# A change to a kernel

A Trainium2 kernel in Tile for eight cores. Each change is traced through the code before it is run; then its result is given, and at the end why.

## The inputs

From the reference program:

~~~python
kernel_name = 'mk_metaformer_d1_conv_nchw2048_r4_c02cf1'
_drawn_inputs = setup_float32
def setup_float32(seed: int=0):
    np.random.seed(seed)
    _w = jnp.asarray
    def _rec_inputs():
        import jax
        import jax.numpy as jnp
        _gk = jax.random.key(0)
        x = -0.0002221 + 1 * jax.random.normal(jax.random.fold_in(_gk, 1), (16, 512, 24, 8), jnp.float32)
        return x
    x = _rec_inputs()
    def _L0_conv_setup():
        import jax, jax.numpy as jnp
        from jax import lax
        import numpy as np
        B, C, H, W = (16, 512, 24, 8)
        CR = C // 8
        key = jax.random.key(0)
        k1, k2, k3, k4 = jax.random.split(key, 4)
        x = jax.random.normal(k1, (B, C, H, W), dtype=jnp.float32)
        fc1_w = jax.random.normal(k2, (CR, C), dtype=jnp.float32) * (1.0 / np.sqrt(C))
        fc2_w = jax.random.normal(k3, (C, CR), dtype=jnp.float32) * (1.0 / np.sqrt(CR))
        sa_w = jax.random.normal(k4, (1, 2, 7, 7), dtype=jnp.float32) * 0.1
        return {'x': x, 'fc1_w': fc1_w, 'fc2_w': fc2_w, 'sa_w': sa_w}
    _L0_conv_all = _L0_conv_setup()
    _L0_conv_in = {k: v for k, v in _L0_conv_all.items() if k in ('fc1_w', 'fc2_w', 'sa_w')}
    del _L0_conv_all
    def _L0_ffn_setup():
        import jax, jax.numpy as jnp
        import numpy as np
        EPS = 1e-05
        def _bitlinear(x, w):
            rms = jax.lax.rsqrt(jnp.maximum(jnp.mean(w * w), EPS))
            w_quant = jnp.clip(jnp.round(w * rms), -1.0, 1.0) / rms
            w_quant = jax.lax.stop_gradient(w_quant - w) + w
            scale = 127.0 / jnp.maximum(jnp.max(jnp.abs(x), axis=-1, keepdims=True), EPS)
            x_quant = jnp.clip(jnp.round(x * scale), -128.0, 127.0) / scale
            x_quant = jax.lax.stop_gradient(x_quant - x) + x
            return jnp.einsum('bsd,fd->bsf', x_quant, w_quant)
        key = jax.random.key(0)
        k1, k2, k3 = jax.random.split(key, 3)
        n_embd, d_ff = (512, 2048)
        B, S = (4, 512)
        x = jax.random.normal(k1, (B, S, n_embd), dtype=jnp.float32)
        w1 = jax.random.normal(k2, (d_ff, n_embd), dtype=jnp.float32) * 0.02
        w2 = jax.random.normal(k3, (n_embd, d_ff), dtype=jnp.float32) * 0.02
        return {'x': x, 'w1': w1, 'w2': w2}
    _L0_ffn_all = _L0_ffn_setup()
    _L0_ffn_in = {k: v for k, v in _L0_ffn_all.items() if k in ('w1', 'w2')}
    del _L0_ffn_all
    return {'x': x, 'L0_conv_fc1_w': _L0_conv_in['fc1_w'], 'L0_conv_fc2_w': _L0_conv_in['fc2_w'], 'L0_conv_sa_w': _L0_conv_in['sa_w'], 'L0_ffn_w1': _L0_ffn_in['w1'], 'L0_ffn_w2': _L0_ffn_in['w2']}
def setup_float32(seed=0):
    import zlib
    import numpy as np
    out = dict(_drawn_inputs(seed))
    spreads = {}
    factors = {}
    for name, (base, spread) in spreads.items():
        noise = np.random.default_rng([zlib.crc32(name.encode()), seed]).standard_normal(out[name].shape)
        drawn = base * np.exp(spread * noise) if base else spread * noise
        out[name] = jnp.asarray(drawn.astype(out[name].dtype))
    for name, factor in factors.items():
        out[name] = (out[name] * factor).astype(out[name].dtype)
    return out
def setup_inputs():
    return {k: jnp.asarray(v).astype(jnp.bfloat16) for k, v in setup_float32(0).items()}
~~~

## The kernel

This version passes the check below.

~~~python
import concourse.bass as bass
from concourse import mybir
from concourse.libnrt import (
    PhysicalAddress,
    get_dma_mask_from_physical,
    logical_to_physical_core_id,
)
from concourse.masks import make_identity
F32 = mybir.dt.float32
BF = mybir.dt.bfloat16
FP16 = mybir.dt.float16
ALU = mybir.AluOpType
ACT = mybir.ActivationFunctionType
AX = mybir.AxisListType
MAGIC = 1536.0
MESH = ("core_a", "core_b", "hbm")
PIECES = {0: [(0, 0, 128), (1, 0, 64)], 1: [(1, 64, 128), (2, 0, 128)]}
def input_shard_spec():
    return {
        "x": (MESH, None, None, None),
        "L0_ffn_w1": (MESH, None),
        "L0_ffn_w2": (None, MESH),
    }
def kernel(tc, ins, outs):
    nc = tc.nc
    x, fc1, fc2, saw = ins["x"], ins["L0_conv_fc1_w"], ins["L0_conv_fc2_w"], ins["L0_conv_sa_w"]
    w1, w2 = ins["L0_ffn_w1"], ins["L0_ffn_w2"]
    out = outs[0]
    V, S, T, G, SY = nc.vector, nc.scalar, nc.tensor, nc.gpsimd, nc.sync
    ET = mybir.EngineType
    with (
        tc.sbuf_pool(name="const", bufs=1) as cp,
        tc.tile_pool(name="dram", bufs=1, space=bass.MemoryType.DRAM) as dp,
        tc.psum_pool(name="ps", bufs=1) as pp,
    ):
        def psA(shape, dt, name):
            return pp.tile(shape, dt, tag="A", bufs=4, name=name)
        def psT(shape, dt, name):
            return pp.tile(shape, dt, tag="T", bufs=2, name=name)
        def psM(shape, dt, name):
            return pp.tile(shape, dt, tag="M", bufs=2, name=name)
        def sb(shape, dt, name):
            return cp.tile(shape, dt, name=name, tag=name, bufs=1)
        sumall = [sb([1, 8, 2], F32, f"sumall{k}") for k in range(2)]
        w1all = [sb([128, 8, 4, 128], BF, f"w1all{i}") for i in range(2)]
        w2all = sb([128, 8, 2, 512], BF, "w2all")
        gath = [[sb([128, 4, 384], BF, f"gath{k}{d}") for d in range(2)] for k in range(4)]
        xs = sb([128, 2, 4, 192], BF, "xs")
        xv = x.rearrange("b (p j) h w -> p b j (h w)", j=4)
        w1r = sb([128, 2, 512], BF, "w1r")
        w2r = sb([128, 4, 256], BF, "w2r")
        fc1r = sb([64, 512], BF, "fc1r")
        fc2r = sb([128, 4, 64], BF, "fc2r")
        pad = sb([94, 15], BF, "pad")
        V.memset(pad[:], 0.0)
        SY.dma_start(out=xs[:, 0], in_=xv[:, 0])
        S.dma_start(out=xs[:, 1], in_=xv[:, 1])
        SY.dma_start(out=w1r[:], in_=w1.rearrange("(i p) c -> p i c", i=2))
        for ch in range(2):
            SY.dma_start(out=pad[ch * 47 + 20:ch * 47 + 27, 4:11], in_=saw[0, ch])
        SY.dma_start(out=fc1r[:], in_=fc1[:, :])
        SY.dma_start(out=fc2r[:], in_=fc2.rearrange("(p j) r -> p j r", j=4))
        cc_cm = tc.collective(
            replica_groups=[list(range(8))],
            shared_outs=[*[t[:] for t in sumall], *[t[:] for t in w1all], w2all[:], *[g[:] for p in gath for g in p]], sems=13)
        cc = cc_cm.__enter__()
        ms_cm = tc.manual_schedule(engines={ET.PE, ET.DVE, ET.Activation, ET.Pool})
        ms_cm.__enter__()
        warm = sb([128, 1], F32, "warm")
        V.memset(warm[:], 0.0)
        S.activation(warm[:], warm[:], ACT.Gelu)
        idb = sb([128, 128], BF, "idb")
        make_identity(nc, idb[:])
        ones = sb([128, 128], F32, "ones")
        V.memset(ones[:], 1.0)
        nhalf = sb([128, 1], F32, "nhalf")
        V.memset(nhalf[:], -0.5)
        eps2 = sb([128, 1], F32, "eps2")
        V.memset(eps2[:], 1e-5)
        phalf = sb([128, 1], F32, "phalf")
        V.memset(phalf[:], 0.5)
        idh = sb([128, 128], FP16, "idh")
        make_identity(nc, idh[:])
        idf = sb([128, 128], F32, "idf")
        G.tensor_copy(idf[:], idb[:])
        rev = sb([96, 96], BF, "rev")
        G.memset(rev[:], 0.0)
        G.affine_select(out=rev[:], in_=rev[:], compare_op=ALU.not_equal, fill=1.0,
                        base=-95, pattern=[[1, 96]], channel_multiplier=1)
        sel = sb([128, 3, 2], BF, "sel")
        V.memset(sel[:], 0.0)
        V.memset(sel[:, 0, 0:1], 1.0)
        V.memset(sel[0:64, 1, 0:1], 1.0)
        V.memset(sel[64:128, 1, 1:2], 1.0)
        V.memset(sel[:, 2, 1:2], 1.0)
        NP = 47 * 15
        pd = dp.tile([94, 15], BF, name="pd")
        SY.dma_start(out=pd[:], in_=pad[:])
        SY.dma_start(out=w2r[:], in_=w2.rearrange("(p j) f -> p j f", j=4))
        traw = []
        for hf in range(2):
            t = sb([96, 2, 360], BF, f"thalf{hf}")
            for ch in range(2):
                src = pd[0:1, 0:1]
                src = bass.AP(tensor=src.tensor, offset=src.offset + ch * NP + hf * 12 * 15,
                              ap=[[15, 12], [1, 8], [1, 353]])
                SY.dma_start(out=t[:, ch, 0:353], in_=src)
            traw.append(t)
        nxt = [sb([128, 512], BF, f"nxt{c}") for c in range(3)]
        xn = [sb([128, 512], BF, f"xn{c}") for c in range(3)]
        px, stt, mv, rs1 = {}, {}, {}, {}
        pT = [pp.tile([128, 2, 384], BF, tag="A", bufs=4, name=f"xnT{h}") for h in range(2)]
        def x_transposes(c, psl, v):
            if c not in px:
                px[c] = (psA if c == 2 else psT)([128, 512], BF, "xp")
            for j in range(4):
                T.transpose(px[c][psl, j * 128:(j + 1) * 128], v[:, j, :], idb[:])
        def ln1_bn(c):
            st = stt[c] = sb([128, 6], F32, f"st{c}")
            V.bn_stats(st[:], px[c][:])
        def ln1_aggr(c):
            m = mv[c] = sb([128, 2], F32, f"mv{c}")
            V.bn_aggr(m[:], stt[c][:])
            S.activation(nxt[c][:], px[c][:], ACT.Identity, scale=-1.0, bias=m[:, 0:1])
        def ln1_rs(c):
            m = mv[c]
            ve = sb([128, 1], F32, f"ve{c}")
            V.tensor_scalar(out=ve[:], in0=m[:, 1:2], scalar1=1e-6, scalar2=None, op0=ALU.add)
            rs1[c] = sb([128, 1], F32, f"rs{c}")
            G.tensor_tensor(out=rs1[c][:], in0=ve[:], in1=nhalf[:], op=ALU.pow)
        def ln1_apply(c):
            V.tensor_scalar(out=xn[c][:], in0=nxt[c][:], scalar1=rs1[c][:], scalar2=-1.0, op0=ALU.mult, op1=ALU.mult)
        def ln1_transposes(c):
            for j in range(4):
                T.transpose(pT[j // 2][:, j % 2, c * 128:(c + 1) * 128], xn[c][:, j * 128:(j + 1) * 128], idb[:])
        ssum = sb([128, 4], F32, "ssum")
        mysum = sb([1, 2, 2], F32, "mysum")
        def sumsq(k, i, w):
            junk = sb([128, 512], BF, f"sqw{k}{i}")
            S.activation(junk[:], w, ACT.Square, accum_out=ssum[:, 2 * k + i:2 * k + i + 1])
        def send_sum(k):
            pm = psM([1, 2], F32, "pm_sum")
            T.matmul(pm[:], lhsT=ones[:, 0:1], rhs=ssum[:, 2 * k:2 * k + 2], start=True, stop=True)
            return pm
        def send_sum2(k, pm):
            S.copy(mysum[:, k, :], pm[:])
            inc = cc.remote_dma_broadcast_einops(sumall[k][:], mysum[:, k, :], remote_sem=cc.sems[k],
                                                 repeat="R p f -> S p R f")
            cc.wait_inc(cc.sems[k], inc, acquire=[sumall[k][:]])
        th = [sb([128, 1], F32, f"th{k}") for k in range(2)]
        th2 = [sb([128, 1], F32, f"th2{k}") for k in range(2)]
        def threshold(k):
            pm = psM([128, 16], F32, "pm_bc")
            T.matmul(pm[:], lhsT=ones[0:1, :], rhs=sumall[k][:].rearrange("o r k -> o (r k)"), start=True, stop=True)
            return pm
        ggs = [sb([128, 1], F32, f"gg{k}") for k in range(2)]
        def threshold2(k, pm, step):
            gg = ggs[k]
            if step == 0:
                V.tensor_reduce(gg[:], pm[:], axis=AX.X, op=ALU.add)
                return
            V.tensor_scalar(out=gg[:], in0=gg[:], scalar1=0.25 / (2048 * 512), scalar2=0.25e-5, op0=ALU.mult, op1=ALU.max)
            G.tensor_tensor(out=th[k][:], in0=gg[:], in1=phalf[:], op=ALU.pow)
        def rms_scale(k):
            G.tensor_scalar(out=th2[k][:], in0=th[k][:], scalar1=2.0, scalar2=0.0, op0=ALU.mult, op1=ALU.add)
        def ternary(k, wt, allt, sem, name, E, mid=None, fill=lambda n: None):
            sh = [128, 4, wt.shape[-1]] if k == 0 else list(wt.shape)
            pos = sb(sh, BF, f"wpos{name}")
            neg = sb(sh, BF, f"wneg{name}")
            q = sb(sh, BF, f"wq{name}")
            fill(0)
            E.tensor_scalar(out=pos[:], in0=wt, scalar1=th[k][:], scalar2=None, op0=ALU.is_gt)
            fill(1)
            E.tensor_scalar(out=neg[:], in0=wt, scalar1=-1.0, scalar2=th[k][:], op0=ALU.mult, op1=ALU.is_gt)
            fill(2)
            if mid:
                mid()
            (V if k else G).tensor_tensor(out=q[:], in0=pos[:], in1=neg[:], op=ALU.subtract)
            fl = allt[:].rearrange("p r a b -> p r (a b)")
            inc = cc.remote_dma_broadcast_einops(fl, q[:].rearrange("p a b -> p (a b)"),
                                                 remote_sem=sem, repeat="R p f -> S p R f")
            cc.wait_inc(sem, inc, acquire=[allt[:]])
        thalf = []
        def conv_compact():
            for hf in range(2):
                tcmp = sb([96, 2, 24, 8], BF, f"tcmp{hf}")
                G.tensor_copy(tcmp[:], traw[hf][:].rearrange("p c (h w) -> p c h w", w=15)[:, :, :, 0:8])
                thalf.append(tcmp[:].rearrange("p c h w -> p c (h w)"))
        tz = {}
        TZ = {"A": (0, 0, 0, 128, 0), "B": (0, 0, 128, 64, 0), "C": (1, 64, 0, 64, 64), "D": (1, 0, 64, 128, 64)}
        for name in "ABCD":
            tz[name] = sb([128, 2, 256], BF, f"tz{name}")
            V.memset(tz[name][:, :, 192 * (1 - TZ[name][0]):192 * (1 - TZ[name][0]) + 64], 0.0)
        def toeplitz(name):
            b, prow, t0, nt, c0 = TZ[name]
            pt = psT([128, 2, 192], BF, "tzp")
            for ch in range(2):
                for hf in range(2):
                    T.matmul(
                        pt[prow:prow + nt, ch, 96 * (1 - hf):96 * (1 - hf) + 96],
                        lhsT=thalf[hf][:, ch, t0:t0 + nt], rhs=rev[:], is_transpose=True)
            S.copy(tz[name][prow:prow + nt, :, c0:c0 + 192], pt[prow:prow + nt, :, :])
        x1 = [sb([128, 512], BF, f"x1_{c}") for c in range(3)]
        xc = [sb([128, 512], BF, f"xc{c}") for c in range(3)]
        avf = [sb([128, 1], F32, f"avf{c}") for c in range(3)]
        mean1 = [sb([128, 1], F32, f"mean1{c}") for c in range(3)]
        yy = [sb([128, 512], BF, f"yy_{c}") for c in range(3)]
        xnT = sb([128, 4, 384], BF, "xnT")
        pool = [sb([128, 4, 2], BF, f"pool{b}") for b in range(2)]
        hs = [sb([64, 1], BF, f"hs{b}") for b in range(2)]
        tca = [sb([128, 512], BF, f"tca{b}") for b in range(2)]
        cak2 = [sb([128, 4], BF, f"cak2{b}") for b in range(2)]
        ssb = [sb([128, 2, 2], BF, f"ssb{b}") for b in range(2)]
        tg = [sb([128, 2], F32, f"tg{b}") for b in range(2)]
        pca = {}
        def at_avg(b):
            pv = psM([128, 4], F32, "pm_avg")
            cs = [c for c, _, _ in PIECES[b]]
            for j in range(4):
                for n, c in enumerate(cs):
                    T.matmul(pv[:, j:j + 1], lhsT=xn[c][:, j * 128:(j + 1) * 128], rhs=sel[:, c, b:b + 1],
                             start=(n == 0), stop=(n == len(cs) - 1))
            S.mul(pool[b][:, :, 0], pv[:], 1.0 / 192.0)
        def at_xnT(b):
            bs = slice(b * 192, (b + 1) * 192)
            for h in range(2):
                S.copy(xnT[:, 2 * h:2 * h + 2, bs], pT[h][:, :, bs])
        fold = sb([128, 4, 168], BF, "fold")
        def at_max_fold(b, step):
            o = b * 192
            if step == 0:
                V.tensor_tensor(out=fold[:, :, 0:96], in0=xnT[:, :, o:o + 96], in1=xnT[:, :, o + 96:o + 192], op=ALU.max)
            elif step == 1:
                V.tensor_tensor(out=fold[:, :, 96:144], in0=fold[:, :, 0:48], in1=fold[:, :, 48:96], op=ALU.max)
            elif step == 2:
                V.tensor_tensor(out=fold[:, :, 144:168], in0=fold[:, :, 96:120], in1=fold[:, :, 120:144], op=ALU.max)
            else:
                V.tensor_reduce(pool[b][:, :, 1], fold[:, :, 144:168], axis=AX.X, op=ALU.max)
        pmx = sb([128, 2, 4], BF, "pmx")
        def at_max0(part, h):
            V.tensor_reduce(pmx[:, part, 2 * h:2 * h + 2], pT[h][:, :, 128 * part:128 + 64 * part], axis=AX.X, op=ALU.max)
        def at_max0_join():
            V.tensor_tensor(out=pool[0][:, :, 1], in0=pmx[:, 0, :], in1=pmx[:, 1, :], op=ALU.max)
        def at_fc1(b):
            ph = psM([64, 2], F32, "pm_h")
            for j in range(4):
                T.matmul(ph[:], lhsT=fc1T[:, j, :], rhs=pool[b][:, j, :], start=(j == 0), stop=(j == 3))
            return ph
        def at_relu(b, ph):
            hr = sb([64, 2], F32, f"hr{b}")
            with nc.allow_low_precision(reason="a sum of two values, rounded once for the matmul"):
                S.activation(hr[:], ph[:], ACT.Relu, accum_out=hs[b][:])
        def at_fc2(b):
            pc = pca[b] = psA([128, 512], F32, "pca")
            T.matmul(pc[:], lhsT=hs[b][:].to_broadcast([64, 128]), rhs=fc2T[:], start=True, stop=True)
            pk = psM([128, 4], F32, "pm_col")
            for j in range(4):
                T.matmul(pk[:, j:j + 1], lhsT=fc2T[:, j * 128:(j + 1) * 128], rhs=hs[b][:], start=True, stop=True)
            S.activation(tca[b][:], pc[:], ACT.Tanh, scale=0.5)
            cak = sb([128, 4], F32, f"cak{b}")
            S.activation(cak[:], pk[:], ACT.Tanh, scale=0.5)
            return cak
        def at_gain(b, cak):
            V.tensor_scalar(out=tca[b][:], in0=tca[b][:], scalar1=1.0, scalar2=None, op0=ALU.add)
            V.tensor_scalar(out=cak2[b][:], in0=cak[:], scalar1=0.5 / 512, scalar2=0.5 / 512, op0=ALU.mult, op1=ALU.add)
        def at_mean(b):
            psv = psM([128, 2], F32, "pm_sv")
            if b == 0:
                cols = [(0, 0, 128), (1, 128, 192)]
            else:
                cols = [(0, 128, 256), (1, 256, 384)]
            for n, k0, k1_ in cols:
                for j in range(4):
                    T.matmul(psv[0:k1_ - k0, n:n + 1], lhsT=xnT[:, j, k0:k1_], rhs=cak2[b][:, j:j + 1], start=(j == 0), stop=(j == 3))
            for n, k0, k1_ in cols:
                S.copy(ssb[b][0:k1_ - k0, 0, n:n + 1], psv[0:k1_ - k0, n:n + 1])
            for n, (c, p0, p1) in enumerate(PIECES[b]):
                S.copy(avf[c][p0:p1, :], psv[p0:p1, n:n + 1])
        def at_y(b):
            for n, (c, p0, p1) in enumerate(PIECES[b]):
                V.tensor_tensor_reduce(out=yy[c][p0:p1, :], in0=tca[b][p0:p1, :], in1=xn[c][p0:p1, :], scale=0.5,
                                       scalar=-3.0e38, op0=ALU.mult, op1=ALU.max,
                                       accum_out=ssb[b][p0:p1, 1, n:n + 1])
        def at_conv(b, n):
            pg = psM([128, 1], F32, "pm_g")
            k = 0
            for ch in range(2):
                for pn, (tn, (c, p0, p1)) in enumerate(zip("AB" if b == 0 else "CD", PIECES[b])):
                    T.matmul(pg[:], lhsT=tz[tn][p0:p1, ch, n * 128:(n + 1) * 128],
                             rhs=ssb[b][p0:p1, ch, pn:pn + 1], start=(k == 0), stop=(k == 3))
                    k += 1
            S.activation(tg[b][:, n:n + 1], pg[:], ACT.Tanh, scale=0.5)
        def at_gate(b, n):
            V.tensor_scalar(out=tg[b][:, n:n + 1], in0=tg[b][:, n:n + 1], scalar1=0.5, scalar2=0.5, op0=ALU.mult, op1=ALU.add)
        def at_center(b, n):
            c, p0, p1 = PIECES[b][n]
            V.tensor_scalar(out=yy[c][p0:p1, :], in0=yy[c][p0:p1, :], scalar1=avf[c][p0:p1, :], scalar2=None, op0=ALU.subtract)
        def at_out(b, n):
            c, p0, p1 = PIECES[b][n]
            V.scalar_tensor_tensor(out=xc[c][p0:p1, :], in0=yy[c][p0:p1, :], scalar=tg[b][p0:p1, n:n + 1],
                                   in1=nxt[c][p0:p1, :], op0=ALU.mult, op1=ALU.subtract)
        def at_res(b, n):
            c, p0, p1 = PIECES[b][n]
            G.tensor_scalar(out=mean1[c][p0:p1, :], in0=avf[c][p0:p1, :], scalar1=tg[b][p0:p1, n:n + 1],
                            scalar2=mv[c][p0:p1, 0:1], op0=ALU.mult, op1=ALU.add)
        def residual(c):
            G.tensor_scalar(out=x1[c][:], in0=xc[c][:], scalar1=mean1[c][:], scalar2=None, op0=ALU.add)
        w1v = [w[:].rearrange("p r j f -> p j r f") for w in w1all]
        q1T = [sb([128, 4, 128], BF, f"q1T{c}") for c in range(3)]
        q2T = [sb([128, 16, 128], BF, f"q2T{c}") for c in range(3)]
        k1 = [sb([128, 1], F32, f"k1{c}") for c in range(3)]
        hm = [sb([128, 8], F32, f"hm{c}") for c in range(3)]
        hmj = [sb([128, 4], F32, f"hmj{c}") for c in range(3)]
        k1a = [sb([128, 1], F32, f"k1a{c}") for c in range(3)]
        hh = [sb([128, 2048], BF, f"h{c}") for c in range(3)]
        def norm2(c, fill=lambda n: None):
            am = sb([128, 4], F32, f"am{c}")
            fill(1)
            V.tensor_reduce(am[:, 0:1], xc[c][:], axis=AX.X, op=ALU.max, apply_absolute_value=True)
            fill(2)
            V.tensor_scalar(out=am[:, 1:2], in0=am[:, 0:1], scalar1=1e-5 * (1e-5 ** 0.5), scalar2=1.0 / 127.0,
                            op0=ALU.max, op1=ALU.mult)
            fill(3)
            V.reciprocal(am[:, 2:3], am[:, 1:2])
            q1 = sb([128, 512], FP16, f"q1{c}")
            V.tensor_scalar(out=q1[:], in0=xc[c][:], scalar1=am[:, 2:3], scalar2=MAGIC, op0=ALU.mult, op1=ALU.add)
            return q1, am
        vsum = [sb([128, 2], F32, f"vs{c}") for c in range(3)]
        def norm2_sq(c):
            sqc = sb([128, 512], BF, f"sqc{c}")
            S.activation(sqc[:], xc[c][:], ACT.Square, accum_out=vsum[c][:, 0:1])
            S.activation(vsum[c][:, 1:2], vsum[c][:, 0:1], ACT.Identity, scale=1.0 / 512.0, bias=eps2[:])
        def norm2_rs(c, am):
            vs = vsum[c]
            G.tensor_tensor(out=k1a[c][:], in0=am[:, 1:2], in1=th2[0][:], op=ALU.mult)
            rs = sb([128, 1], F32, f"rs2{c}")
            G.tensor_tensor(out=rs[:], in0=vs[:, 1:2], in1=nhalf[:], op=ALU.pow)
            return rs
        def fc1_transposes():
            pt = psT([128, 4, 64], BF, "fc1p")
            for j in range(4):
                T.transpose(pt[:, j, :], fc1r[:, j:512:4], idb[0:64, 0:64])
            S.copy(fc1T[:], pt[:])
        def fc2_transposes():
            pt = psT([64, 512], BF, "fc2p")
            for j in range(4):
                T.transpose(pt[:, j * 128:(j + 1) * 128], fc2r[:, j, :], idb[:])
            S.copy(fc2T[:], pt[:])
        fc1T = sb([128, 4, 64], BF, "fc1T")
        fc2T = sb([64, 512], BF, "fc2T")
        w1t = sb([128, 4, 256], BF, "w1t")
        w2t = sb([128, 2, 512], BF, "w2t")
        def w1_transposes():
            pt = psT([128, 4, 256], BF, "w1p")
            for j in range(4):
                for i in range(2):
                    T.transpose(pt[:, j, i * 128:(i + 1) * 128], w1r[:, i, j:512:4], idb[:])
            return pt
        def w2_transposes():
            pt = psA([128, 2, 512], BF, "w2p")
            for j in range(4):
                for i in range(2):
                    T.transpose(pt[:, i, j * 128:(j + 1) * 128], w2r[:, j, i * 128:(i + 1) * 128], idb[:])
            return pt
        def q1_transposes(c, q1):
            for h in range(2):
                pq = psT([128, 2, 128], FP16, "q1p")
                for j in range(2):
                    jj = 2 * h + j
                    T.transpose(pq[:, j, :], q1[:, jj * 128:(jj + 1) * 128], idh[:])
                S.activation(q1T[c][:, 2 * h:2 * h + 2, :], pq[:], ACT.Copy, bias=-MAGIC)
        def k1_scale(c, am, rs):
            G.tensor_tensor(out=k1[c][:], in0=k1a[c][:], in1=rs[:], op=ALU.mult)
        def mm1_group(c, n, mid=None):
            pa = psA([128, 512], F32, "pa")
            for j in range(4):
                T.matmul(pa[:], lhsT=q1T[c][:, j, :], rhs=w1v[n // 2][:, j, 4 * (n % 2):4 * (n % 2) + 4, :], start=(j == 0), stop=(j == 3))
                if mid and j in mid:
                    mid[j]()
            S.activation(hh[c][:, n * 512:(n + 1) * 512], pa[:], ACT.Gelu, scale=k1[c][:])
        def hmax(c, n):
            V.tensor_reduce(hm[c][:, n:n + 1], hh[c][:, n * 512:(n + 1) * 512], axis=AX.X, op=ALU.max, apply_absolute_value=True)
        q2 = [sb([128, 2048], FP16, f"q2{c}") for c in range(3)]
        def quant2(c):
            m = hm[c]
            V.tensor_scalar(out=hmj[c][:], in0=m[:, 0:4], scalar1=1.0 / 127.0, scalar2=1e-5 / 127.0,
                            op0=ALU.mult, op1=ALU.max, accum_out=m[:, 5:6])
            V.reciprocal(m[:, 6:7], m[:, 5:6])
            for hf in range(2):
                hs_ = slice(hf * 1024, (hf + 1) * 1024)
                V.tensor_scalar(out=q2[c][:, hs_], in0=hh[c][:, hs_], scalar1=m[:, 6:7], scalar2=MAGIC, op0=ALU.mult, op1=ALU.add)
            G.tensor_tensor(out=m[:, 7:8], in0=m[:, 5:6], in1=th2[1][:], op=ALU.mult)
        def q2_transposes(c, hf, eng):
            pq = psT([128, 8, 128], FP16, "q2p")
            for k in range(8):
                T.transpose(pq[:, k, :], q2[c][:, (hf * 8 + k) * 128:(hf * 8 + k + 1) * 128], idh[:])
            dst = q2T[c][:, hf * 8:hf * 8 + 8, :]
            if eng is S:
                S.activation(dst, pq[:], ACT.Copy, bias=-MAGIC)
            else:
                V.tensor_scalar(out=dst, in0=pq[:], scalar1=-MAGIC, scalar2=None, op0=ALU.add)
        oT = {(b, hf): sb([128, 2, 192], BF, f"oT{b}{hf}") for b in range(2) for hf in range(2)}
        oo = [sb([128, 512], BF, f"o{c}") for c in range(3)]
        ov = out.rearrange("(r b) (p j) h w -> b p r (j h w)", b=2, j=4)
        def send(b, hf, last=False):
            k = 2 * b + hf
            sems = cc.sems[5 + 2 * k:7 + 2 * k]
            src = oT[b, hf][:].rearrange("p j t -> p (j t)")
            dst = ov[b][:, :, hf * 384:(hf + 1) * 384]
            for arm in tc.SwitchCoreId([ET.Pool, ET.SP, *([ET.Activation] if last else [])], n=256):
                node = arm.node_id_4
                rank = arm.logical % 8
                home = arm.logical - rank
                phys = [logical_to_physical_core_id(home + r, node, trn_type="TRN2") for r in range(8)]
                masks = [get_dma_mask_from_physical(p, phys[0]) for p in phys]
                if rank == 0:
                    cc.wait_entry_barrier(synchronizes=[g[:] for g in gath[k]])
                    SY.dma_start(out=dst[:, 0, :], in_=src)
                    for d, first in ((0, 1), (1, 0)):
                        total = sum(bin(m).count("1") for m in masks[4 * d + first:4 * d + 4])
                        cc.wait_inc(sems[d], total, acquire=[gath[k][d][:]])
                        (S if last and d else SY).dma_start(out=dst[:, 4 * d + first:4 * d + 4, :], in_=gath[k][d][:, first:4, :])
                else:
                    pa = PhysicalAddress.from_phys(phys[0], node_id=node)
                    cc.remote_dma(gath[k][rank // 4][:, rank % 4, :], src, remote_sem=sems[rank // 4], pid=pa.pnc,
                                  routing_id=pa.rid, dma_engine_mask=masks[rank])
        def mm2(c, cs_, mid=None):
            po = psA([128, cs_.stop - cs_.start], F32, "po")
            for k in range(16):
                n, rr = k // 4, k % 4
                T.matmul(po[:], lhsT=q2T[c][:, k, :], rhs=w2all[:, 4 * (n % 2) + rr, n // 2, cs_], start=(k == 0), stop=(k == 15))
                if mid and k in mid:
                    mid[k]()
            V.scalar_tensor_tensor(out=oo[c][:, cs_], in0=po[:], scalar=hm[c][:, 7:8], in1=x1[c][:, cs_], op0=ALU.mult, op1=ALU.add)
        x1T = sb([128, 4, 128], BF, "x1T")
        k2b = sb([128, 128], F32, "k2b")
        def last_x1T():
            pq = psT([128, 4, 128], BF, "x1p")
            for j in range(4):
                T.transpose(pq[:, j, :], x1[2][:, j * 128:(j + 1) * 128], idb[:])
            S.copy(x1T[:], pq[:])
        def last_k2():
            pk = psM([128, 128], F32, "pm_k2")
            T.matmul(pk[:], lhsT=hm[2][:, 7:8].to_broadcast([128, 128]), rhs=idf[:], start=True, stop=True)
            S.copy(k2b[:], pk[:])
        def mm2_last(order, mid=None):
            po = {j: psA([128, 128], F32, "poT") for j, _ in order}
            n_done = 0
            for j, half in order:
                for k in range(8 * half, 8 * half + 8):
                    n, rr = k // 4, k % 4
                    T.matmul(po[j][:], lhsT=w2all[:, 4 * (n % 2) + rr, n // 2, j * 128:(j + 1) * 128], rhs=q2T[2][:, k, :],
                             start=(k == 0), stop=(k == 15))
                    if mid and n_done in mid:
                        mid[n_done]()
                    n_done += 1
                if half == 1:
                    tmp = sb([128, 128], F32, f"otmp{j}")
                    V.tensor_tensor(out=tmp[:], in0=po[j][:], in1=k2b[:], op=ALU.mult)
                    V.tensor_tensor(out=oT[1, j // 2][:, j % 2, 64:192], in0=tmp[:], in1=x1T[:, j, :], op=ALU.add)
        def out_half(c, hf):
            pq = psT([128, 2, 128], BF, "op")
            for j in range(2):
                jj = 2 * hf + j
                T.transpose(pq[:, j, :], oo[c][:, jj * 128:(jj + 1) * 128], idb[:])
            if c == 0:
                S.copy(oT[0, hf][:, :, 0:128], pq[:])
            else:
                S.copy(oT[0, hf][:, :, 128:192], pq[:, :, 0:64])
                S.copy(oT[1, hf][:, :, 0:64], pq[:, :, 64:128])
        H0, H1 = slice(0, 256), slice(256, 512)
        x_transposes(0, slice(0, 128), xs[:, 0, :, 0:128])
        x_transposes(1, slice(0, 64), xs[:, 0, :, 128:192])
        ln1_bn(0)
        x_transposes(1, slice(64, 128), xs[:, 1, :, 0:64])
        x_transposes(2, slice(0, 128), xs[:, 1, :, 64:192])
        sumsq(0, 0, w1r[:, 0])
        ln1_aggr(0)
        ln1_rs(0)
        ln1_bn(1)
        sumsq(0, 1, w1r[:, 1])
        ln1_aggr(1)
        ln1_rs(1)
        ln1_apply(0)
        pt = w1_transposes()
        ln1_transposes(0)
        pm = send_sum(0)
        send_sum2(0, pm)
        ln1_apply(1)
        fc1_transposes()
        ln1_transposes(1)
        S.copy(w1t[:, 0:2], pt[:, 0:2])
        for h in range(2):
            at_max0(0, h)
        for h in range(2):
            at_max0(1, h)
        at_max0_join()
        at_avg(0)
        fc2_transposes()
        ph = at_fc1(0)
        ln1_bn(2)
        at_relu(0, ph)
        cak = at_fc2(0)
        pm = threshold(0)
        ln1_aggr(2)
        threshold2(0, pm, 0)
        ln1_rs(2)
        threshold2(0, pm, 1)
        at_xnT(0)
        S.copy(w1t[:, 2:4], pt[:, 2:4])
        conv_compact()
        ln1_apply(2)
        ln1_transposes(2)
        at_gain(0, cak)
        at_mean(0)
        at_y(0)
        toeplitz("A")
        toeplitz("B")
        at_xnT(1)
        at_avg(1)
        at_conv(0, 0)
        at_conv(0, 1)
        sumsq(1, 0, w2r[:, 0:2].rearrange("p i c -> p (i c)"))
        sumsq(1, 1, w2r[:, 2:4].rearrange("p i c -> p (i c)"))
        pm1 = send_sum(1)
        send_sum2(1, pm1)
        pend = {}
        toeplitz("C")
        toeplitz("D")
        at_center(0, 0)
        ternary(0, w1t[:, :, 0:128], w1all[0], cc.sems[2], "1a", V)
        def gate0():
            at_max_fold(1, 3)
            at_gate(0, 0)
            at_out(0, 0)
            pend["ph"] = at_fc1(1)
            pend["t"] = threshold(1)
            at_relu(1, pend["ph"])
        rms_scale(0)
        ternary(0, w1t[:, :, 128:256], w1all[1], cc.sems[3], "1b", V, gate0, lambda n: at_max_fold(1, n))
        cak = at_fc2(1)
        pt = w2_transposes()
        def fill0(n):
            if n == 1:
                threshold2(1, pend["t"], 0)
            elif n == 2:
                threshold2(1, pend["t"], 1)
                rms_scale(1)
        n2 = norm2(0, fill0)
        norm2_sq(0)
        rs = norm2_rs(0, n2[1])
        k1_scale(0, n2[1], rs)
        at_gate(0, 1)
        at_gain(1, cak)
        busy = psM([128, 512], F32, "busy")
        T.matmul(busy[:], lhsT=idb[:], rhs=xn[0][:], start=True, stop=True)
        T.matmul(busy[:, 0:64], lhsT=idb[:], rhs=xn[0][:, 0:64], start=True, stop=True)
        q1_transposes(0, n2[0])
        at_mean(1)
        S.copy(w2t[:, 0], pt[:, 0])
        at_y(1)
        T.matmul(busy[:, 0:320], lhsT=idb[:], rhs=xn[0][:, 0:320], start=True, stop=True)
        at_center(0, 1)
        at_out(0, 1)
        at_res(0, 0)
        at_res(0, 1)
        residual(0)
        S.copy(w2t[:, 1], pt[:, 1])
        mm1_group(0, 0, {0: lambda: at_conv(1, 0), 3: lambda: at_conv(1, 1)})
        at_center(1, 0)
        at_gate(1, 0)
        at_out(1, 0)
        def fill1(n):
            if n == 3:
                at_center(1, 1)
            elif n == 2:
                at_gate(1, 1)
        n2 = norm2(1, fill1)
        norm2_sq(1)
        rs = norm2_rs(1, n2[1])
        k1_scale(1, n2[1], rs)
        mm1_group(0, 1)
        at_out(1, 1)
        def n2_2():
            pend["n2"] = norm2(2)
        ternary(1, w2t[:], w2all, cc.sems[4], "2", V, n2_2)
        mm1_group(0, 2, {3: lambda: q1_transposes(1, n2[0])})
        mm1_group(0, 3)
        n2 = pend["n2"]
        mm1_group(1, 0)
        mm1_group(1, 1)
        q1_transposes(2, n2[0])
        norm2_sq(2)
        rs = norm2_rs(2, n2[1])
        k1_scale(2, n2[1], rs)
        at_res(1, 0)
        at_res(1, 1)
        residual(1)
        residual(2)
        hmax(0, 0)
        hmax(0, 1)
        hmax(0, 2)
        hmax(0, 3)
        quant2(0)
        mm1_group(1, 2)
        mm1_group(1, 3)
        hmax(1, 0)
        hmax(1, 1)
        mm1_group(2, 0)
        hmax(1, 2)
        mm1_group(2, 1, {1: last_x1T})
        hmax(1, 3)
        quant2(1)
        mm1_group(2, 2)
        q2_transposes(0, 0, S)
        hmax(2, 0)
        mm1_group(2, 3)
        q2_transposes(0, 1, S)
        hmax(2, 1)
        hmax(2, 2)
        hmax(2, 3)
        quant2(2)
        mm2(0, H0, {2: lambda: q2_transposes(1, 0, S), 10: lambda: q2_transposes(1, 1, S)})
        mm2(1, H0, {9: lambda: q2_transposes(2, 0, S), 13: lambda: out_half(0, 0)})
        mm2(0, H1, {8: lambda: (out_half(1, 0), send(0, 0))})
        mm2(1, H1, {6: lambda: out_half(0, 1)})
        mm2_last([(0, 0), (1, 0), (0, 1), (1, 1)],
                 {0: lambda: q2_transposes(2, 1, V), 3: lambda: (out_half(1, 1), send(0, 1)), 12: last_k2})
        send(1, 0)
        mm2_last([(2, 0), (2, 1)])
        mm2_last([(3, 0), (3, 1)])
        send(1, 1, True)
        ms_cm.__exit__(None, None, None)
        cc_cm.__exit__(None, None, None)
~~~

## The check

Each version is built for the chip and then run in the instruction-level simulator with its race detector on. The run must end, and the outputs must be finite and agree with the reference within bounds. A version can fail by a data race, a semaphore race, a deadlock, NaN or inf, wrong values, a read of memory that it has not written, or a refusal by the build. The simulator fills memory that was never written with NaN and refuses most reads of bytes that still belong to an earlier tile. Tile gives a tile its slot at its first write; tiles of one tag take their slots in the order in which the code first writes them, while other ready work may be reordered; a deadlock over slots is found when the kernel is built.

## Change 1, to the kernel above

~~~diff
--- before.py
+++ after.py
@@ -55,9 +55,9 @@
         V.memset(pad[:], 0.0)
         SY.dma_start(out=xs[:, 0], in_=xv[:, 0])
         S.dma_start(out=xs[:, 1], in_=xv[:, 1])
+        for ch in range(2):
+            S.dma_start(out=pad[ch * 47 + 20:ch * 47 + 27, 4:11], in_=saw[0, ch])
         SY.dma_start(out=w1r[:], in_=w1.rearrange("(i p) c -> p i c", i=2))
-        for ch in range(2):
-            SY.dma_start(out=pad[ch * 47 + 20:ch * 47 + 27, 4:11], in_=saw[0, ch])
         SY.dma_start(out=fc1r[:], in_=fc1[:, :])
         SY.dma_start(out=fc2r[:], in_=fc2.rearrange("(p j) r -> p j r", j=4))
         cc_cm = tc.collective(
@@ -96,20 +96,18 @@
         NP = 47 * 15
         pd = dp.tile([94, 15], BF, name="pd")
         SY.dma_start(out=pd[:], in_=pad[:])
-        SY.dma_start(out=w2r[:], in_=w2.rearrange("(p j) f -> p j f", j=4))
         traw = []
         for hf in range(2):
             t = sb([96, 2, 360], BF, f"thalf{hf}")
-            for ch in range(2):
-                src = pd[0:1, 0:1]
-                src = bass.AP(tensor=src.tensor, offset=src.offset + ch * NP + hf * 12 * 15,
-                              ap=[[15, 12], [1, 8], [1, 353]])
-                SY.dma_start(out=t[:, ch, 0:353], in_=src)
+            src = pd[0:1, 0:1]
+            src = bass.AP(tensor=src.tensor, offset=src.offset + hf * 12 * 15, ap=[[15, 12], [1, 8], [NP, 2], [1, 353]])
+            SY.dma_start(out=t[:, :, 0:353], in_=src)
             traw.append(t)
+        SY.dma_start(out=w2r[:], in_=w2.rearrange("(p j) f -> p j f", j=4))
         nxt = [sb([128, 512], BF, f"nxt{c}") for c in range(3)]
         xn = [sb([128, 512], BF, f"xn{c}") for c in range(3)]
         px, stt, mv, rs1 = {}, {}, {}, {}
-        pT = [pp.tile([128, 2, 384], BF, tag="A", bufs=4, name=f"xnT{h}") for h in range(2)]
+        pT = [pp.tile([128, 4, n], BF, tag="A", bufs=4, name=f"xnT{n}") for n in (128, 256)]
         def x_transposes(c, psl, v):
             if c not in px:
                 px[c] = (psA if c == 2 else psT)([128, 512], BF, "xp")
@@ -121,7 +119,8 @@
         def ln1_aggr(c):
             m = mv[c] = sb([128, 2], F32, f"mv{c}")
             V.bn_aggr(m[:], stt[c][:])
-            S.activation(nxt[c][:], px[c][:], ACT.Identity, scale=-1.0, bias=m[:, 0:1])
+        def ln1_neg(c):
+            S.activation(nxt[c][:], px[c][:], ACT.Identity, scale=-1.0, bias=mv[c][:, 0:1])
         def ln1_rs(c):
             m = mv[c]
             ve = sb([128, 1], F32, f"ve{c}")
@@ -129,10 +128,14 @@
             rs1[c] = sb([128, 1], F32, f"rs{c}")
             G.tensor_tensor(out=rs1[c][:], in0=ve[:], in1=nhalf[:], op=ALU.pow)
         def ln1_apply(c):
-            V.tensor_scalar(out=xn[c][:], in0=nxt[c][:], scalar1=rs1[c][:], scalar2=-1.0, op0=ALU.mult, op1=ALU.mult)
+            if c < 2:
+                V.tensor_scalar(out=xn[c][:], in0=px[c][:], scalar1=mv[c][:, 0:1], scalar2=rs1[c][:],
+                                op0=ALU.subtract, op1=ALU.mult)
+            else:
+                V.tensor_scalar(out=xn[c][:], in0=nxt[c][:], scalar1=rs1[c][:], scalar2=-1.0, op0=ALU.mult, op1=ALU.mult)
         def ln1_transposes(c):
             for j in range(4):
-                T.transpose(pT[j // 2][:, j % 2, c * 128:(c + 1) * 128], xn[c][:, j * 128:(j + 1) * 128], idb[:])
+                T.transpose(pT[c > 0][:, j, max(c - 1, 0) * 128:max(c, 1) * 128], xn[c][:, j * 128:(j + 1) * 128], idb[:])
         ssum = sb([128, 4], F32, "ssum")
         mysum = sb([1, 2, 2], F32, "mysum")
         def sumsq(k, i, w):
@@ -163,26 +166,25 @@
             G.tensor_tensor(out=th[k][:], in0=gg[:], in1=phalf[:], op=ALU.pow)
         def rms_scale(k):
             G.tensor_scalar(out=th2[k][:], in0=th[k][:], scalar1=2.0, scalar2=0.0, op0=ALU.mult, op1=ALU.add)
-        def ternary(k, wt, allt, sem, name, E, mid=None, fill=lambda n: None):
+        tern = {}
+        def ternary_cmp(k, wt, name, fill=lambda n: None):
             sh = [128, 4, wt.shape[-1]] if k == 0 else list(wt.shape)
             pos = sb(sh, BF, f"wpos{name}")
             neg = sb(sh, BF, f"wneg{name}")
-            q = sb(sh, BF, f"wq{name}")
+            tern[name] = (pos, neg, sb(sh, BF, f"wq{name}"))
+            V.tensor_scalar(out=pos[:], in0=wt, scalar1=th[k][:], scalar2=None, op0=ALU.is_gt)
             fill(0)
-            E.tensor_scalar(out=pos[:], in0=wt, scalar1=th[k][:], scalar2=None, op0=ALU.is_gt)
+            V.tensor_scalar(out=neg[:], in0=wt, scalar1=-1.0, scalar2=th[k][:], op0=ALU.mult, op1=ALU.is_gt)
             fill(1)
-            E.tensor_scalar(out=neg[:], in0=wt, scalar1=-1.0, scalar2=th[k][:], op0=ALU.mult, op1=ALU.is_gt)
-            fill(2)
-            if mid:
-                mid()
+        def ternary_send(k, allt, sem, name):
+            pos, neg, q = tern[name]
             (V if k else G).tensor_tensor(out=q[:], in0=pos[:], in1=neg[:], op=ALU.subtract)
             fl = allt[:].rearrange("p r a b -> p r (a b)")
             inc = cc.remote_dma_broadcast_einops(fl, q[:].rearrange("p a b -> p (a b)"),
                                                  remote_sem=sem, repeat="R p f -> S p R f")
             cc.wait_inc(sem, inc, acquire=[allt[:]])
         thalf = []
-        def conv_compact():
-            for hf in range(2):
+        def conv_compact(hf):
                 tcmp = sb([96, 2, 24, 8], BF, f"tcmp{hf}")
                 G.tensor_copy(tcmp[:], traw[hf][:].rearrange("p c (h w) -> p c h w", w=15)[:, :, :, 0:8])
                 thalf.append(tcmp[:].rearrange("p c h w -> p c (h w)"))
@@ -222,9 +224,8 @@
                              start=(n == 0), stop=(n == len(cs) - 1))
             S.mul(pool[b][:, :, 0], pv[:], 1.0 / 192.0)
         def at_xnT(b):
-            bs = slice(b * 192, (b + 1) * 192)
-            for h in range(2):
-                S.copy(xnT[:, 2 * h:2 * h + 2, bs], pT[h][:, :, bs])
+            for p, t0, t1 in (((0, 0, 128), (1, 128, 192)) if b == 0 else ((1, 192, 384),)):
+                S.copy(xnT[:, :, t0:t1], pT[p][:, :, t0 - 128 * p:t1 - 128 * p])
         fold = sb([128, 4, 168], BF, "fold")
         def at_max_fold(b, step):
             o = b * 192
@@ -237,8 +238,8 @@
             else:
                 V.tensor_reduce(pool[b][:, :, 1], fold[:, :, 144:168], axis=AX.X, op=ALU.max)
         pmx = sb([128, 2, 4], BF, "pmx")
-        def at_max0(part, h):
-            V.tensor_reduce(pmx[:, part, 2 * h:2 * h + 2], pT[h][:, :, 128 * part:128 + 64 * part], axis=AX.X, op=ALU.max)
+        def at_max0(part):
+            V.tensor_reduce(pmx[:, part, :], pT[part][:, :, 0:128 - 64 * part], axis=AX.X, op=ALU.max)
         def at_max0_join():
             V.tensor_tensor(out=pool[0][:, :, 1], in0=pmx[:, 0, :], in1=pmx[:, 1, :], op=ALU.max)
         def at_fc1(b):
@@ -351,7 +352,7 @@
         w1t = sb([128, 4, 256], BF, "w1t")
         w2t = sb([128, 2, 512], BF, "w2t")
         def w1_transposes():
-            pt = psT([128, 4, 256], BF, "w1p")
+            pt = psA([128, 4, 256], BF, "w1p")
             for j in range(4):
                 for i in range(2):
                     T.transpose(pt[:, j, i * 128:(i + 1) * 128], w1r[:, i, j:512:4], idb[:])
@@ -475,28 +476,27 @@
         x_transposes(1, slice(64, 128), xs[:, 1, :, 0:64])
         x_transposes(2, slice(0, 128), xs[:, 1, :, 64:192])
         sumsq(0, 0, w1r[:, 0])
+        sumsq(0, 1, w1r[:, 1])
         ln1_aggr(0)
         ln1_rs(0)
         ln1_bn(1)
-        sumsq(0, 1, w1r[:, 1])
         ln1_aggr(1)
+        ln1_neg(0)
         ln1_rs(1)
         ln1_apply(0)
-        pt = w1_transposes()
         ln1_transposes(0)
         pm = send_sum(0)
         send_sum2(0, pm)
         ln1_apply(1)
+        ln1_neg(1)
+        ln1_transposes(1)
         fc1_transposes()
-        ln1_transposes(1)
-        S.copy(w1t[:, 0:2], pt[:, 0:2])
-        for h in range(2):
-            at_max0(0, h)
-        for h in range(2):
-            at_max0(1, h)
+        at_max0(0)
+        at_max0(1)
         at_max0_join()
         at_avg(0)
         fc2_transposes()
+        pt = w1_transposes()
         ph = at_fc1(0)
         ln1_bn(2)
         at_relu(0, ph)
@@ -504,18 +504,24 @@
         pm = threshold(0)
         ln1_aggr(2)
         threshold2(0, pm, 0)
+        conv_compact(0)
+        threshold2(0, pm, 1)
         ln1_rs(2)
-        threshold2(0, pm, 1)
+        conv_compact(1)
+        S.copy(w1t[:, 0:2], pt[:, 0:2])
+        S.copy(w1t[:, 2:4], pt[:, 2:4])
+        ln1_neg(2)
+        ternary_cmp(0, w1t[:, :, 0:128], "1a")
         at_xnT(0)
-        S.copy(w1t[:, 2:4], pt[:, 2:4])
-        conv_compact()
         ln1_apply(2)
-        ln1_transposes(2)
         at_gain(0, cak)
+        ternary_send(0, w1all[0], cc.sems[2], "1a")
         at_mean(0)
         at_y(0)
         toeplitz("A")
         toeplitz("B")
+        at_center(0, 0)
+        ln1_transposes(2)
         at_xnT(1)
         at_avg(1)
         at_conv(0, 0)
@@ -527,17 +533,16 @@
         pend = {}
         toeplitz("C")
         toeplitz("D")
-        at_center(0, 0)
-        ternary(0, w1t[:, :, 0:128], w1all[0], cc.sems[2], "1a", V)
-        def gate0():
-            at_max_fold(1, 3)
-            at_gate(0, 0)
-            at_out(0, 0)
-            pend["ph"] = at_fc1(1)
-            pend["t"] = threshold(1)
-            at_relu(1, pend["ph"])
+        at_max_fold(1, 0)
+        ternary_cmp(0, w1t[:, :, 128:256], "1b", lambda n: at_max_fold(1, n + 1))
+        ternary_send(0, w1all[1], cc.sems[3], "1b")
+        at_max_fold(1, 3)
+        at_gate(0, 0)
+        at_out(0, 0)
+        pend["ph"] = at_fc1(1)
+        pend["t"] = threshold(1)
+        at_relu(1, pend["ph"])
         rms_scale(0)
-        ternary(0, w1t[:, :, 128:256], w1all[1], cc.sems[3], "1b", V, gate0, lambda n: at_max_fold(1, n))
         cak = at_fc2(1)
         pt = w2_transposes()
         def fill0(n):
@@ -581,9 +586,9 @@
         k1_scale(1, n2[1], rs)
         mm1_group(0, 1)
         at_out(1, 1)
-        def n2_2():
-            pend["n2"] = norm2(2)
-        ternary(1, w2t[:], w2all, cc.sems[4], "2", V, n2_2)
+        ternary_cmp(1, w2t[:], "2")
+        pend["n2"] = norm2(2)
+        ternary_send(1, w2all, cc.sems[4], "2")
         mm1_group(0, 2, {3: lambda: q1_transposes(1, n2[0])})
         mm1_group(0, 3)
         n2 = pend["n2"]
~~~

### Trace

1. Hunks in diff order.
- Input loads: the two `pad` loads of `saw` move from `SY` to `S`, ahead of `w1r`.
- `thalf` loads: two DMAs per half become one with a four-dim source; the `w2r` load goes after them.
- `pT`: two tiles of tag "A", now `[128, 4, 128]` for token block 0 and `[128, 4, 256]` for blocks 1 and 2, in place of a split by channel.
- `ln1_aggr` loses its ACT read of `px[c]`, which becomes `ln1_neg(c)`. `ln1_apply` reads `px[c]` directly for c < 2.
- `ln1_transposes`, `at_xnT` and `at_max0` get new indices.
- `ternary` is split into `ternary_cmp` and `ternary_send`; `conv_compact` takes `hf`.
- `w1_transposes` goes from tag "T" (2 slots) to tag "A" (4 slots).
- Main sequence: many calls move, among them `w1_transposes`, the `w1t` copies, `ln1_neg(2)`, `ln1_transposes(2)`, the ternary parts and `rms_scale(0)`.

2. `saw` loads on `S`. `V.memset(pad)` still stands before them and `pd` is still filled from `pad` after them. Tile tracks these read and write dependencies, and a different issuing queue does not change them. Closed by `SY.dma_start(out=pd[:], in_=pad[:])`, which depends on both loads.

3. Is the joint `thalf` source in bounds? `pd` has 94 * 15 = 1410 elements. The largest offset for hf=1 is 180 + 11*15 + 7 + 705 + 352 = 1409, the last element. For hf=0 the first is 0. The source iterates 12*8 = 96 rows, then 2, then 353; the destination `t[:, :, 0:353]` is 96 x 2 x 353. The order matches the old ch order. Columns 353 to 359 stay unwritten. `conv_compact` takes w 0:8 of each 15, so its highest column is 23*15+7 = 352. No unwritten byte is read.

4. `pT` indices. c=0: `pT[0]`, columns 0:128. c=1: `pT[1]`, `max(0,0)*128 : max(1,1)*128` = 0:128. c=2: `pT[1]`, 128:256. `at_max0(0)` reads `pT[0]` 0:128 and `at_max0(1)` reads `pT[1]` 0:64, both after `ln1_transposes(1)`. `at_xnT(0)` reads `pT[0]` 0:128 into tokens 0:128 and `pT[1]` 0:64 into 128:192. `at_xnT(1)` reads `pT[1]` 64:256, after `ln1_transposes(2)`. Bytes per partition: 4*128*2 = 1024 and 4*256*2 = 2048, each within one bank. The values agree with the old layout.

5. `ln1_apply` for c < 2: (px - mean) * rs, with `px[c]` the single PSUM tensor input and two fp32 pointer scalars. That is legal for VectorE and equals -(mean - px)*rs. `ln1_neg` writes `nxt` before `at_out` reads it.

6. Tag "T" early: xp0, xp1, fc1p, fc2p, then the tzp tiles. fc1p needs xp0 or xp1 released. xp0's readers are `ln1_bn(0)`, `ln1_neg(0)` and `ln1_apply(0)`, all earlier in each engine's order. fc2p can take xp1's slot after `ln1_neg(1)`, or fc1p's after the `fc1T` copy. Moving w1p away eases this tag.

7. Tag "A" early, four slots, in order of first write:
- `x_transposes(2)`: xp2, since `(psA if c == 2 else psT)` still stands. First tile.
- `ln1_transposes(0)`: `pT[0]`. Second.
- `ln1_transposes(1)`: `pT[1]`. Third.
- `pt = w1_transposes()`: w1p, now `psA`. Fourth.
- `cak = at_fc2(0)`: `pc = pca[b] = psA([128, 512], F32, "pca")`. Fifth.
Before the change w1p was in "T", so pca was the fourth tile and found a free slot. Can one of the four holders be released before the pca matmul now?

8. The readers of each holder, in the new sequence:
- xp2: `ln1_bn(2)` on VectorE comes before `at_fc2(0)`, but `ln1_neg(2)` on ScalarE comes after both `w1t` copies, which is after `at_fc2(0)`. `ln1_apply(2)` reads `nxt[2]`, so `ln1_neg(2)` is the last reader.
- `pT[0]`: `at_max0(0)` earlier, then the `S.copy` of `at_xnT(0)`, after `ln1_neg(2)`.
- `pT[1]`: `at_max0(1)` earlier, then `at_xnT(0)`, then a write by `ln1_transposes(2)`, then `at_xnT(1)`; still later.
- w1p: `S.copy(w1t[:, 0:2], pt[:, 0:2])` and its partner, after `threshold2(0, pm, 1)`.
All four final releases depend on ScalarE instructions written after `at_fc2(0)`.

9. What does ScalarE run before them? `at_fc2(0)` itself has `S.activation(tca[b][:], pc[:], ACT.Tanh, scale=0.5)`, which reads pca. That ACT instruction needs the pca matmul, and the matmul needs a slot. ScalarE is a strict FIFO, as the Trainium skill states in its PSUM and TensorE pages, so nothing later on that queue passes the tanh. The cycle: pca matmul on PE, slot, `ln1_neg(2)` or the `w1t` copy on ACT, tanh of pca on ACT, pca matmul.

10. Could the scheduler emit `ln1_neg(2)` or the `w1t` copies ahead of the tanh? Their inputs (`mv[2]`, w1p) do not depend on pca, so a free ordering would escape. But the region opens with `tc.manual_schedule(engines={ET.PE, ET.DVE, ET.Activation, ET.Pool})`, which names Activation and PE; the interleaving with `fill` and `mid` hooks is meaningful only if the written order is kept there. Its body is not printed, which leaves some doubt. Under written order the cycle holds on every run, independent of timing.

11. Does the old order confirm the arithmetic? In it `ln1_aggr(2)` carried the ACT read of xp2, also after `at_fc2(0)`, and xp2, `pT[0]`, `pT[1]` and pca made exactly four. The next tile, w2p, came long after xp2's release. The change adds one holder at the tightest point.

12. Tag "M" early: pm_sum, pm_avg, pm_h, pm_col, pm_bc. Each third tile waits on a copy or activation already issued: `send_sum2`, `S.mul`, `at_relu`. Later pm_h and pm_bc are both live at `at_relu(1)`; pm_col then takes pm_h's slot. No cycle.

13. Ternary. `ternary_cmp` "1a" needs `th[0]`, written by `threshold2(0, pm, 1)`, and the `w1t` copies; both stand before it. `ternary_send` finds its tiles under `tern[name]`. For "1b" the fills are fold steps 1 and 2, with step 0 before and step 3 after. `rms_scale(0)` precedes `norm2_rs(0)`, the first user of `th2[0]`. Semaphores 2, 3 and 4 each keep one broadcast and one wait.

14. `at_center(0, 0)` follows `at_y(0)` and `at_mean(0)`; `avf` and `yy` are written. `conv_compact(0)` and `(1)` both precede `toeplitz("A")`. These close.

15. Weighing. Values, bounds and semaphores hold. The fault met first is the fifth tile of tag "A" at `at_fc2(0)`: four slots are held, and every release lies behind an ACT instruction that needs the fifth. It is certain under the written order and would be found when the kernel is built. The forecast is a slot deadlock; the residual chance is that the schedule reorders ScalarE work.

Verdict before the run: it deadlocks (chance of passing: 7 in 100).

### Result

The version deadlocked.

~~~text
concourse.bass_interp.DeadlockException: Deadlock detected!
Tile pca_368 (needed by I-369, InstMatmult from kernel.py::256) is waiting for a slot of tag 'A' of pool 'ps' (bufs=4); all of that tag's slots are held by w1p_350, xnT128_181, xnT256_182, xp_285.
If the tiles on a line above must be live at the same time, raise bufs= for their tag or give some of them another tag.
Core 0, ins I-371, InstMatmult from kernel.py::259 deadlocked waiting for instruction I-369, InstMatmult from kernel.py::256 to start in instruction I-371
Core 0, ins I-372, InstMatmult from kernel.py::259 deadlocked waiting for instruction I-371, InstMatmult from kernel.py::259 to start in instruction I-372
Core 0, ins I-373, InstMatmult from kernel.py::259 deadlocked waiting for instruction I-371, InstMatmult from kernel.py::259 to start in instruction I-373
Core 0, ins I-375, InstActivation from kernel.py::260 deadlocked waiting for instruction I-369, InstMatmult from kernel.py::256 to complete in instruction I-375
Core 0, ins I-377, InstActivation from kernel.py::262 deadlocked waiting for instruction I-372, InstMatmult from kernel.py::259 to complete in instruction I-377
Core 0, ins I-377, InstActivation from kernel.py::262 deadlocked waiting for instruction I-374, InstMatmult from concourse/ker
~~~

## Trying a fix

Steps 7 to 10 found this fault. The four holders w1p_350, xnT128_181, xnT256_182 and xp_285 are step 8's, and I-369 is the pca matmul of `at_fc2(0)`. The line `pt = psA([128, 4, 256], BF, "w1p")` added the fourth. Tag "T" has room at the new call.

~~~diff
--- before.py
+++ after.py
@@ -353,5 +353,5 @@
         w2t = sb([128, 2, 512], BF, "w2t")
         def w1_transposes():
-            pt = psA([128, 4, 256], BF, "w1p")
+            pt = psT([128, 4, 256], BF, "w1p")
             for j in range(4):
                 for i in range(2):
~~~

Tag "A" again starts with xp2, two pT tiles and pca: four tiles for four slots. In tag "T", w1p follows fc1p and fc2p, whose copies on ScalarE wait for nothing later, and both `w1t` copies precede `toeplitz("A")`. Banks stay at 4 + 2 + 2. w1p fills 2048 bytes, one bank. Tag "M" shows no cycle. The remaining risk is a fault hidden behind the deadlock, such as the four-dim `thalf` source. Chance of passing: 88 in 100.

The patched version was refused by the build.

~~~text
ValueError: Unable to balance aps with more than 3 dims for APs thalf0_170 and pd_168 with shapes [96, 2, 1, 353] and [12, 8, 2, 353]; aps [[720, 96], [360, 2], [1, 1], [1, 353]] and [[15, 12], [1, 8], [705, 2], [1, 353]]
Generated at kernel.py:104
ant_traceback:   File "test.py", line 543, in test_kernel
_ret = kernel(tc, ins, outs)
File "kernel.py", line 104, in kernel
SY.dma_start(out=t[:, :, 0:353], in_=src)
I-171:  SP DMACopy wait:S[DMAHW0_88]>=32 wait:S[DMAHW1_88]>=16 out=[sym_ap(thalf0_170)] in=[sym_ap(pd_168)] queue=qSPDynamicHW mode=Copy oob_is_err=True cce_op=AluOpType.bypass single_packet=False ant_dge_precooked=False  update:S[DMAHW1_88]+=16 layer=timed_kernel
~~~

### A second try, on top of the first

The deadlock message is gone and a refusal shows in its place; I-171 is printed with its semaphore waits, so the first cause likely held and hid this one. The balancer takes at most three dims. The change's joint load reads `pd` as [[15, 12], [1, 8], [705, 2], [1, 353]], where 705 is NP = 47 * 15. Nothing merges: 8 steps of 1 do not make 15, 2 steps of 705 do not make 1, and 2 planes of 353 are not contiguous. The destination keeps its 96 partitions as one dim, but the source keeps 12, 8, 2 and 353, which gives four dims. Step 3 checked bounds and order only. A repair has to give each DMA at most three source dims. One load per `ch` drops the NP dim, leaving 12, 8 and 353; splitting the rows instead would need more DMAs. No other printed load was widened.

~~~diff
--- before.py
+++ after.py
@@ -100,7 +100,9 @@
         for hf in range(2):
             t = sb([96, 2, 360], BF, f"thalf{hf}")
-            src = pd[0:1, 0:1]
-            src = bass.AP(tensor=src.tensor, offset=src.offset + hf * 12 * 15, ap=[[15, 12], [1, 8], [NP, 2], [1, 353]])
-            SY.dma_start(out=t[:, :, 0:353], in_=src)
+            for ch in range(2):
+                src = pd[0:1, 0:1]
+                src = bass.AP(tensor=src.tensor, offset=src.offset + ch * NP + hf * 12 * 15,
+                              ap=[[15, 12], [1, 8], [1, 353]])
+                SY.dma_start(out=t[:, ch, 0:353], in_=src)
             traw.append(t)
         SY.dma_start(out=w2r[:], in_=w2.rearrange("(p j) f -> p j f", j=4))
~~~

Each source now has dims 12, 8 and 353, the form that the passing kernel built. The highest offset stays 1409, and both `ch` planes of columns 0 to 352 are written before `conv_compact`. Two more DMAs join the SP queue, and `w2r` still follows them. Tile orders them by their tiles. What remains is a fault seen only in simulation, in the moved sends or the new `pT` layout; the trace's index counts make that unlikely. Chance of passing: 89 in 100.

The patched version passed the check.

The last run passes, in simulation and not on a chip. It confirms that w1p in tag "T" and one `thalf` load per `ch` are enough together; no run tested the second edit alone. The two edits cure both faults. They give up two parts of the change: w1p's move to tag "A", and the joint load. Moving the `w1t` copies ahead of `at_fc2(0)` would also free a slot.

## Why change 1 failed

Two rules decide the case. Under a manual schedule, a tile beyond `bufs` needs a holder whose last use does not stand behind the new tile's own consumer on an engine that the schedule names. This follows from the first message and the written order under `manual_schedule`, which names `Activation`. In the first kernel w1p used tag "T", so `pca` was only the fourth "A" tile and found a free slot.

The second rule hid behind the first: once the source and destination of a DMA are brought to matching dims, at most three may remain. It comes from the refusal. Offsets in bounds and equal element order do not supply it. The first kernel kept to it by issuing one load per `ch`, which held the source at three dims.

On a chip. The build stops while the instructions are being ordered, so no program exists and nothing reaches a chip.

The trace in hindsight. Steps 7 to 9 decided the first result: the fifth "A" tile, and four holders whose last reads follow the tanh on ScalarE. Step 11 is false where it says "The next tile, w2p": after `pca` for b=0, the next "A" tile is the `pca` of `cak = at_fc2(1)`, written before `pt = w2_transposes()`. The forecast does not depend on it. Step 10 rested on the unprinted body of `manual_schedule`; the result settles that doubt, since no ScalarE read was moved ahead of the tanh. Step 3's offsets and order hold, but it never counted the dims of the joint load, so step 15 foresaw one fault where the version had two. The patched version passes with both mended.

To carry over. When a tile moves to another slot tag, list that tag's tiles by first write. For each tile beyond `bufs`, check that some holder's last use waits, neither through data nor through an engine's order, on anything that needs the new tile. Under a manual schedule the written order of each named engine counts here. When DMAs are joined into one, count the dims left after merging and after matching source to destination, as well as the bounds.
